# A change to a kernel

A Trainium2 kernel in raw Bass. Each change is traced through the code before it is run; then its result is given, and at the end why.

## The inputs

From the reference program:

~~~python
kernel_name = 'mk_xattn_ffn_d1_seqx_r4_4c352e'
~~~

The reference program's inputs, by name, type and shape:

~~~text
x: float32 [4, 512, 512]
ctx_1024: float32 [4, 512, 256]
L0_xattn_Wq: float32 [128, 256]
L0_xattn_bq: float32 [128]
L0_xattn_Wk: float32 [128, 256]
L0_xattn_bk: float32 [128]
L0_ffn_W_up: float32 [512, 512]
L0_ffn_W_down: float32 [512, 512]
L0_ffn_W_gate: float32 [8, 512]
L0_ffn_W_expert: float32 [512, 512]
~~~

## The kernel

This version passes the check below. Parts that the changes do not touch are left out, as marked.

~~~python
from contextlib import ExitStack
import concourse.bass as bass
from concourse import mybir
ALU = mybir.AluOpType
ACT = mybir.ActivationFunctionType
AX = mybir.AxisListType
F32 = mybir.dt.float32
PART = mybir.dt.float16
P = 128
W_SCALE = 2.0**4
EPS = 1e-5
def build(nc, x, xT, ctxT, WqkbT, WupT, WdownT, Wexpg, out):
    B, _, LT, D = x.shape
    KT = D // P
    L = LT * P
    CT = ctxT.shape[2]
    H = (WqkbT.shape[1] - 2) // (2 * CT)
    E = Wexpg.shape[1] // KT - D
    A_SCALE = float(D)
    assert D == L and H == P and E == 8 and B == 4 and LT == 4 and CT == 2
    es = ExitStack()
    def sb(name, shape, dt=F32):
        return es.enter_context(nc.sbuf_tensor(name, shape, dt))
    def bank(name):
        return es.enter_context(nc.psum_tensor(name, [P, 512], F32))
    def sem(name):
        return es.enter_context(nc.semaphore(name))
    with es:
        x_sb = sb("x_sb", [P, LT, D])
        xT_sb = sb("xT_sb", [P, KT, L])
        xT_hi = sb("xT_hi", [P, KT, L], PART)
        xT_lo = sb("xT_lo", [P, KT, L], PART)
        ctx_sb = [sb(f"ctx_sb{i}", [P, CT, L]) for i in range(2)]
        ctx_hi = [sb(f"ctx_hi{i}", [P, CT, L], PART) for i in range(2)]
        ctx_lo = [sb(f"ctx_lo{i}", [P, CT, L], PART) for i in range(2)]
# ... lines 36 to 43 left out
        yT = sb("yT", [P, 2 * KT, L], PART)
# ... lines 45 to 50 left out
        wqk_hi = sb("wqk_hi", [P, CT, 2, H], PART)
        wqk_lo = sb("wqk_lo", [P, CT, 2, H], PART)
# ... lines 53 to 55 left out
        wexp = wexpg[:, 0:KT * D].rearrange("p (k d) -> p k d", k=KT)
        wgate = wexpg[:, KT * D:KT * (D + E)].rearrange("p (k e) -> p k e", k=KT)
        wexp_hi = sb("wexp_hi", [P, KT, D], PART)
        wexp_lo = sb("wexp_lo", [P, KT, D], PART)
# ... lines 60 to 94 left out
        ctx_in = [sem(f"ctx_in{i}") for i in range(2)]
        xT0b_in = sem("xT0b_in")
        x_in, xT_in = sem("x_in"), sem("xT_in")
        wqk_in = sem("wqk_in")
        wup_in, wexp_in, wdown_in = sem("wup_in"), sem("wexp_in"), sem("wdown_in")
        out_stored = [sem(f"out_stored{t}") for t in range(LT)]
        zeros_ready, constants_ready = sem("zeros_ready"), sem("constants_ready")
        bias_ready = sem("bias_ready")
        wqk_hi_ready, wqk_split = sem("wqk_hi_ready"), sem("wqk_split")
        wgate_scaled, wgate_hi_ready, wgate_split = sem("wgate_scaled"), sem("wgate_hi_ready"), sem("wgate_split")
        wexp_scaled, wexp_hi_ready, wexp_split = sem("wexp_scaled"), sem("wexp_hi_ready"), sem("wexp_split")
        wup_hi_ready, wup_split = sem("wup_hi_ready"), sem("wup_split")
        wdown_scaled, wdown_hi_ready, wdown_split = sem("wdown_scaled"), sem("wdown_hi_ready"), sem("wdown_split")
        ctx0a_hi_ready, ctx0b_hi_ready, ctx1_hi_ready = (
            sem("ctx0a_hi_ready"), sem("ctx0b_hi_ready"), sem("ctx1_hi_ready"))
        ctx_hi_ready, ctx_split = sem("ctx_hi_ready"), sem("ctx_split")
        xT0b_hi_ready = sem("xT0b_hi_ready")
        xT_hi_ready, xT_split = sem("xT_hi_ready"), sem("xT_split")
        proj0_ready, proj_ready = sem("proj0_ready"), sem("proj_ready")
        qk0_hi_ready, qk0_split = sem("qk0_hi_ready"), sem("qk0_split")
        qk_hi_ready, qk_split = sem("qk_hi_ready"), sem("qk_split")
        energy_ready = sem("energy_ready")
        max_ready, neg_max_ready = sem("max_ready"), sem("neg_max_ready")
# ... lines 118 to 125 left out
        mix_ready = sem("mix_ready")
# ... lines 127 to 138 left out
        expert_ready, base_ready = sem("expert_ready"), sem("base_ready")
        up_ready, hT_hi_ready, hT_split = sem("up_ready"), sem("hT_hi_ready"), sem("hT_split")
        down_ready, out_ready = sem("down_ready"), sem("out_ready")
        def proj_bank(b, i):
            return big[i] if b == 0 else big[6 + i] if b == 1 else big[4 + i]
        def energy_bank(b, m):
            return big[m] if b == 0 and m >= 2 else big[4 + m]
        def turned_bank(m):
            return big[4 + m % 2]
        def low(t):
            return big[t]
        def high(t):
            return big[4 + t]
        gate_bank = big[3]
        first_parts = ((1, slice(0, L), proj_bank(0, 1)), (0, slice(0, P), big[3]), (0, slice(P, L), proj_bank(0, 0)))
        TURNED_Y = 2
        def nth_sent(b, t):
            return b * LT + t + 1 - TURNED_Y
        def times_sent(b, t):
            return b + (t >= TURNED_Y)
        halves = (slice(0, KT // 2), slice(KT // 2, KT))
        def down_parts(b, t):
            if b == B - 1 and t == LT - 1:
                return (slice(0, D // 2), high(t)), (slice(D // 2, D // 2 + P), low(0)), (slice(D - P, D), low(1))
            return ((slice(0, D), high(t)),)
        block = es.enter_context(nc.Block())
        @block.sync
        def _(sp):
            def load_ctx(b):
                if b >= 2:
                    sp.wait_ge(ctx_split, (b - 1) * CT)
                sp.dma_start(ctx_sb[b % 2][:], ctxT[b]).then_inc(ctx_in[b % 2], 16)
            def load_x(b):
                if b >= 1:
                    sp.wait_ge(x2_ready, b * LT)
                sp.dma_start(x_sb[:], x[b]).then_inc(x_in, 16)
            def load_xT(b):
                sp.wait_ge(xT_split, b * 2)
                sp.dma_start(xT_sb[:], xT[b]).then_inc(xT_in, 16)
            def turn_attn(b):
                sp.wait_ge(mix_ready, b * LT)
                for m in range(KT):
                    sp.wait_ge(attn_split, (b - 1) * KT + m + 1)
                    sp.dma_start_transpose(attnT[:, :, m * P:(m + 1) * P], attn[:, m, :]).then_inc(attnT_in, 16)
            def turn_y(b):
                if b >= 1:
                    sp.wait_ge(expert_ready, b * LT)
                for t in range(LT) if b >= 1 else range(TURNED_Y, LT):
                    sp.wait_ge(y_split, nth_sent(b, t))
                    sp.dma_start_transpose(yT[:, :, t * P:(t + 1) * P], y_hl[:, t, :]).then_inc(yT_in[t], 16)
            def store(b, tiles):
                for t in tiles:
                    for h, (cols, _) in enumerate(down_parts(b, t)):
                        sp.wait_ge(out_ready, b * LT + t + h + 1)
                        sp.dma_start(out[b, :, t, cols], base[:, t, cols]).then_inc(out_stored[t], 16)
            sp.dma_start(wqkb[:], WqkbT).then_inc(wqk_in, 16)
            load_ctx(1)
            sp.dma_start(xT_sb[:, halves[0], :], xT[0][:, halves[0], :]).then_inc(xT_in, 16)
            sp.dma_start(xT_sb[:, halves[1], :], xT[0][:, halves[1], :]).then_inc(xT0b_in, 16)
            load_x(0)
            sp.dma_start(wexpg[:], Wexpg).then_inc(wexp_in, 16)
            sp.dma_start(wup[:], WupT).then_inc(wup_in, 16)
            load_xT(1)
            sp.dma_start(wdown[:], WdownT).then_inc(wdown_in, 16)
            for b in range(B - 1):
                turn_y(b)
                load_x(b + 1)
                if b + 2 < B:
                    load_ctx(b + 2)
                turn_attn(b + 1)
                if b + 2 < B:
                    load_xT(b + 2)
                store(b, (0, 1, 2, 3) if b < B - 2 else (0, 1))
            turn_y(B - 1)
            store(B - 2, (2, 3))
            store(B - 1, (0, 1, 2, 3))
            for t in range(LT):
                sp.wait_ge(out_stored[t], (B + 2 * (t == LT - 1)) * 16)
        @block.tensor
        def _(pe):
            def product(bank_out, lhs_hi, lhs_lo, rhs_hi, rhs_lo, n):
                for k in range(n):
                    pe.matmul(bank_out, lhs_hi(k), rhs_hi(k), start=(k == 0), stop=False)
                    pe.matmul(bank_out, lhs_hi(k), rhs_lo(k), start=False, stop=False)
                    mm = pe.matmul(bank_out, lhs_lo(k), rhs_hi(k), start=False, stop=(k == n - 1))
                return mm
            def project(b):
                pe.wait_ge(ctx_split, b * CT + CT)
                hi, lo = ctx_hi[b % 2], ctx_lo[b % 2]
                for i in range(2):
                    pe.wait_ge(out_ready, (b - 2) * LT + i + 1)
                    product(proj_bank(b, i)[:], lambda c: wqk_hi[:, c, i, :], lambda c: wqk_lo[:, c, i, :],
                            lambda c: hi[:, c, :], lambda c: lo[:, c, :], CT).then_inc(proj_ready, 1)
            def project_second_high(i):
                pe.wait_ge(ctx1_hi_ready, 1)
                for c in range(CT):
                    pe.matmul(proj_bank(1, i)[:], wqk_hi[:, c, i, :], ctx_hi[1][:, c, :], start=(c == 0), stop=False)
                    pe.matmul(proj_bank(1, i)[:], wqk_lo[:, c, i, :], ctx_hi[1][:, c, :], start=False, stop=False)
            def project_second_low():
                pe.wait_ge(ctx_split, 2 * CT)
                for i in range(2):
                    for c in range(CT):
                        mm = pe.matmul(proj_bank(1, i)[:], wqk_hi[:, c, i, :], ctx_lo[1][:, c, :],
                                       start=False, stop=(c == CT - 1))
                    mm.then_inc(proj_ready, 1)
            def energies(b, tiles):
                pe.wait_ge(qk_split, b * 2)
                for m in tiles:
                    if b == 1:
                        pe.wait_ge(turned_split, KT)
                    else:
                        pe.wait_ge(out_ready, (b - 2) * LT + m + 1)
                    rows = slice(m * P, m * P + P)
                    product(energy_bank(b, m)[:], lambda k: qk_hi[:, 0, rows], lambda k: qk_lo[:, 0, rows],
                            lambda k: qk_hi[:, 1, :], lambda k: qk_lo[:, 1, :], 1).then_inc(energy_ready, 1)
            def project_first():
                def part(n, w, x, c, first=False, last=False):
                    i, cols, to = first_parts[n]
                    return pe.matmul(to[:, cols], w[:, c, i, :], x[:, c, cols], start=first, stop=last)
                hi, lo = ctx_hi[0], ctx_lo[0]
                pe.wait_ge(ctx0a_hi_ready, 1)
                pe.wait_ge(wqk_hi_ready, 1)
                for n in range(3):
                    part(n, wqk_hi, hi, 0, first=True)
                pe.wait_ge(ctx0b_hi_ready, 1)
                part(0, wqk_hi, hi, 1)
                pe.wait_ge(wqk_split, 1)
                for c in range(CT):
                    part(0, wqk_lo, hi, c)
                for n in (1, 2):
                    part(n, wqk_hi, hi, 1)
                pe.wait_ge(ctx_split, 1)
                part(0, wqk_hi, lo, 0)
                for n in (1, 2):
                    part(n, wqk_lo, hi, 0)
                pe.wait_ge(ctx_split, CT)
                part(0, wqk_hi, lo, 1, last=True).then_inc(proj0_ready, 1)
                for n in (1, 2):
                    part(n, wqk_lo, hi, 1)
                    part(n, wqk_hi, lo, 0)
                    part(n, wqk_hi, lo, 1, last=True).then_inc(proj0_ready, 1)
            def energies_first():
                def high_part(m):
                    pe.matmul(energy_bank(0, m)[:], qk_hi[:, 0, m * P:m * P + P], qk_hi[:, 1, :], start=True, stop=False)
                def low_parts(m):
                    rows = slice(m * P, m * P + P)
                    pe.matmul(energy_bank(0, m)[:], qk_hi[:, 0, rows], qk_lo[:, 1, :], start=False, stop=False)
                    pe.matmul(energy_bank(0, m)[:], qk_lo[:, 0, rows], qk_hi[:, 1, :],
                              start=False, stop=True).then_inc(energy_ready, 1)
                pe.wait_ge(qk0_hi_ready, 2)
                high_part(0)
                pe.wait_ge(qk0_split, 2)
                low_parts(0)
                pe.wait_ge(qk0_hi_ready, 3)
                for m in range(1, KT):
                    high_part(m)
                pe.wait_ge(qk0_split, 3)
                for m in range(1, KT):
                    low_parts(m)
            def turn_first(m):
                pe.wait_ge(attn_ready, m + 1)
                if m >= 2:
                    pe.wait_ge(turned_split, m - 1)
                for k in range(KT):
                    mm = pe.transpose(turned_bank(m)[:, k * P:(k + 1) * P], ex[:, m, k * P:(k + 1) * P], identity[:])
                mm.then_inc(turned_ready, 1)
            def turn_y_first(t):
                pe.wait_ge(y_ready, t + 1)
                for k in range(KT):
                    mm = pe.transpose(low(t)[:, k * P:(k + 1) * P], y[:, t, k * P:(k + 1) * P], identity[:])
                mm.then_inc(y_turned, 1)
            def mix_product(t, cols):
                rows = slice(t * P, t * P + P)
                return product(low(t)[:, cols], lambda k: xT_hi[:, k, rows], lambda k: xT_lo[:, k, rows],
                               lambda k: attnT[:, k, cols], lambda k: attnT[:, KT + k, cols], KT)
            def mix_first(tiles):
                pe.wait_ge(turned_split, KT)
                for t in tiles:
                    mix_product(t, slice(2 * P, D)).then_inc(mix_ready, 1)
            def mix(b, tiles):
                pe.wait_ge(attnT_in, b * KT * 16)
                pe.wait_ge(xT_split, b * 2 + 2)
                for t in tiles:
                    pe.wait_ge(base_ready, (b - 1) * LT + t + 1)
                    mix_product(t, slice(0, D)).then_inc(mix_ready, 1)
            def expert(b, tiles):
                if b == 0:
                    pe.wait_ge(wexp_split, KT)
                for t in tiles:
                    if times_sent(b, t):
                        pe.wait_ge(yT_in[t], times_sent(b, t) * 16)
                    else:
                        pe.wait_ge(y_turned_split, t + 1)
                    pe.wait_ge(x2_ready, b * LT + t + 1)
                    if t == LT - 1:
                        pe.wait_ge(logits_ready, b + 1)
                    rows = slice(t * P, t * P + P)
                    product(low(t)[:], lambda k: yT[:, k, rows], lambda k: yT[:, KT + k, rows],
                            lambda k: wexp_hi[:, k, :], lambda k: wexp_lo[:, k, :], KT).then_inc(expert_ready, 1)
            def gates(b, tiles):
                if b == 0:
                    pe.wait_ge(wgate_split, 1)
                pe.wait_ge(x2_ready, b * LT + LT)
                if tiles[-1] == LT - 1:
                    pe.wait_ge(yT_in[LT - 1], times_sent(b, LT - 1) * 16)
                for t in tiles:
                    rows = slice(t * P, t * P + P)
                    g = gate_bank[:, t * 2 * E:(t + 1) * 2 * E]
                    for k in range(KT):
                        pe.matmul(g, yT[:, k, rows], wgate_hl[:, k, :, :].rearrange("p a e -> p (a e)"),
                                  start=(k == 0), stop=False)
                        mm = pe.matmul(g[:, 0:E], yT[:, KT + k, rows], wgate_hl[:, k, 0, :],
                                       start=False, stop=(k == KT - 1))
                if tiles[-1] == LT - 1:
                    mm.then_inc(gate_ready, 1)
            def up(b):
                if b == 0:
                    pe.wait_ge(wup_split, KT)
                for f in range(KT):
                    if b < B - 1:
                        pe.wait_ge(exp_ready, (b + 1) * KT + f + 1)
                    else:
                        pe.wait_ge(out_ready, (b - 1) * LT + f + 1)
                    rows = slice(f * P, f * P + P)
                    product(high(f)[:], lambda k: wup_hi[:, k, rows], lambda k: wup_lo[:, k, rows],
                            lambda k: yT[:, k, :], lambda k: yT[:, KT + k, :], KT).then_inc(up_ready, 1)
            def down(b, tiles):
                if b == 0:
                    pe.wait_ge(wdown_split, KT)
                pe.wait_ge(hT_split, b * KT + KT)
                for t in tiles:
                    rows = slice(t * P, t * P + P)
                    for cols, to in down_parts(b, t):
                        if to is low(0):
                            pe.wait_ge(base_ready, b * LT + 1)
                        elif to is low(1):
                            pe.wait_ge(base_ready, b * LT + 2)
                        product(to[:, cols], lambda k: hT_hi[:, k, rows], lambda k: hT_lo[:, k, rows],
                                lambda k: wdown_hi[:, k, cols], lambda k: wdown_lo[:, k, cols], KT).then_inc(down_ready, 1)
            def keep_warm(bank_out, n):
                for _ in range(n):
                    pe.matmul(bank_out[:], zeros[:, 0:P], zeros[:], start=True, stop=True)
            pe.wait_ge(zeros_ready, 1)
            keep_warm(high(0), 10)
            project_first()
            project_second_high(0)
            energies_first()
            project_second_high(1)
            pe.wait_ge(constants_ready, 2)
            turn_first(0)
            project_second_low()
            pe.wait_ge(xT_hi_ready, 1)
            pe.wait_ge(xT0b_hi_ready, 1)
            pe.wait_ge(turned_hi_ready, 1)
            for t in range(2):
                for k in range(KT):
                    pe.matmul(low(t)[:, 0:P], xT_hi[:, k, t * P:(t + 1) * P], attnT[:, k, 0:P], start=(k == 0), stop=False)
            turn_first(1)
            pe.wait_ge(turned_split, 1)
            for t in range(2):
                for k in range(KT):
                    pe.matmul(low(t)[:, 0:P], xT_hi[:, k, t * P:(t + 1) * P], attnT[:, KT + k, 0:P], start=False, stop=False)
            pe.wait_ge(xT_split, 2)
            for t in range(2):
# ... lines 403 to 447 left out
        def _(act):
            def ctx_high(b):
                act.wait_ge(ctx_in[b % 2], 16 * (b // 2 + 1))
                if b == 2:
                    act.wait_ge(proj0_ready, 3)
                else:
                    act.wait_ge(proj_ready, (b - 2) * 2)
                nc.scalar.copy(ctx_hi[b % 2][:], ctx_sb[b % 2][:]).then_inc(ctx_hi_ready, 1)
            def xT_high(b):
                act.wait_ge(xT_in, b * 16 + 16)
                if b >= 1:
                    act.wait_ge(mix_ready, b * LT)
                for h in halves if b >= 1 else halves[:1]:
                    nc.scalar.copy(xT_hi[:, h, :], xT_sb[:, h, :]).then_inc(xT_hi_ready, 1)
            def qk_high_first():
                for n, (i, cols, at) in enumerate(first_parts):
                    act.wait_ge(proj0_ready, n + 1)
                    nc.scalar.activation(qk_hi[:, i, cols], at[:, cols], ACT.Identity,
                                         bias=bias_scaled[:, i:i + 1]).then_inc(qk0_hi_ready, 1)
            def qk_high(b):
                act.wait_ge(energy_ready, b * KT)
                for i in range(2):
                    act.wait_ge(proj_ready, (b - 1) * 2 + i + 1)
                    nc.scalar.activation(qk_hi[:, i, :], proj_bank(b, i)[:], ACT.Identity,
                                         bias=bias_scaled[:, i:i + 1]).then_inc(qk_hi_ready, 1)
            def exps(b, m):
                act.wait_ge(neg_max_ready, b * KT + m + 1)
                if b == 1:
                    act.wait_ge(turned_ready, m + 1)
                if b >= 2:
                    act.wait_ge(attn_split, (b - 2) * KT + m + 1)
                nc.scalar.activation(ex[:, m, :], energy_bank(b, m)[:], ACT.Exp, bias=neg_max[:, b, m:m + 1],
                                     scale=1 / W_SCALE**2, accum_out=row_sum[:, b, m:m + 1]).then_inc(exp_ready, 1)
            def normalize_first(m):
                act.wait_ge(row_inv_ready, m + 1)
                nc.scalar.mul(ex[:, m, :], ex[:, m, :], row_inv[:, 0, m:m + 1]).then_inc(attn_ready, 1)
            def turned_high(m):
                act.wait_ge(turned_ready, m + 1)
                nc.scalar.mul(attnT[:, 0:KT, m * P:(m + 1) * P], turned_bank(m)[:].rearrange("p (k c) -> p k c", k=KT),
                              A_SCALE).then_inc(turned_hi_ready, 1)
            def attn_high(b, m):
                act.wait_ge(row_scale_ready, b)
                if b >= 2:
                    act.wait_ge(attnT_in, (b - 1) * KT * 16)
                nc.scalar.mul(attn[:, m, 0:D], ex[:, m, :], row_scale[:, b, m:m + 1]).then_inc(attn_hi_ready, 1)
            def centre(b, t):
                n = b * LT + t
                act.wait_ge(var2_ready, 2 * n + 2)
                nc.scalar.activation(x2[:, t, :], x2[:, t, :], ACT.Identity, bias=neg_mean2[:, b, t:t + 1]).then_inc(x2_centred, 1)
                act.wait_ge(x2_centred, n + 1)
                act.wait_ge(rstd2_ready, n + 1)
            def norm_first(t):
                centre(0, t)
                nc.scalar.mul(y[:, t, :], x2[:, t, :], rstd2[:, 0, t:t + 1]).then_inc(y_ready, 1)
            def norm(b, t):
                centre(b, t)
                if b >= 1 and times_sent(b - 1, t):
                    act.wait_ge(yT_in[t], times_sent(b - 1, t) * 16)
                nc.scalar.mul(y_hl[:, t, 0:D], x2[:, t, :], rstd2[:, b, t:t + 1]).then_inc(y_hi_ready, 1)
            def y_turned_high(t):
                act.wait_ge(y_turned, t + 1)
                nc.scalar.copy(yT[:, 0:KT, t * P:(t + 1) * P],
                               low(t)[:].rearrange("p (k c) -> p k c", k=KT)).then_inc(y_turned_hi, 1)
            def shift_x2(b, t):
                act.wait_ge(shift2_ready, b + 1)
                if times_sent(b, t):
                    act.wait_ge(y_split, nth_sent(b, t))
                nc.scalar.activation(x2[:, t, :], x2[:, t, :], ACT.Identity, bias=shift2[:, b, t:t + 1]).then_inc(x2_shifted, 1)
            def gate_exp(b):
                act.wait_ge(top_diff_ready, b + 1)
                nc.scalar.activation(top_exp[:, b, :, :], top_diff[:, b, :, :], ACT.Exp,
                                     scale=1 / W_SCALE).then_inc(top_exp_ready, 1)
            def relu_high(b, f):
                act.wait_ge(up_ready, b * KT + f + 1)
                if b >= 1:
                    act.wait_ge(down_ready, b * LT)
                nc.scalar.activation(hT_hi[:, f, :], high(f)[:], ACT.Relu).then_inc(hT_hi_ready, 1)
            def weight_scale(arrived, w, scaled):
                act.wait_ge(arrived, 16)
                nc.scalar.mul(w, w, W_SCALE).then_inc(scaled, 1)
            def weight_high(arrived, hi, w, ready):
                act.wait_ge(arrived, 16)
                nc.scalar.mul(hi, w, W_SCALE).then_inc(ready, 1)
            def weight_round(scaled, n, hi, w, ready):
                act.wait_ge(scaled, n)
                nc.scalar.copy(hi, w).then_inc(ready, 1)
            nc.scalar.dma_start(ctx_sb[0][:], ctxT[0]).then_inc(ctx_in[0], 16)
            act.wait_ge(wqk_in, 16)
            nc.scalar.mul(wqk_hi[:], wqk, W_SCALE).then_inc(wqk_hi_ready, 1)
            nc.scalar.mul(bias_scaled[:], bias, W_SCALE).then_inc(bias_ready, 1)
            act.wait_ge(ctx_in[0], 16)
            nc.scalar.copy(ctx_hi[0][:, 1, :], ctx_sb[0][:, 1, :]).then_inc(ctx0b_hi_ready, 1)
            act.wait_ge(bias_ready, 1)
            qk_high_first()
            xT_high(0)
            exps(0, 0)
            normalize_first(0)
            exps(0, 1)
            turned_high(0)
            normalize_first(1)
            exps(0, 2)
            turned_high(1)
            exps(0, 3)
# ... lines 551 to 554 left out
            qk_high(1)
            weight_round(wexp_scaled, 1, wexp_hi[:, 0, :], wexp[:, 0, :], wexp_hi_ready)
            weight_round(wexp_scaled, 2, wexp_hi[:, 1, :], wexp[:, 1, :], wexp_hi_ready)
            weight_round(wexp_scaled, KT, wexp_hi[:, halves[1], :], wexp[:, halves[1], :], wexp_hi_ready)
# ... lines 559 to 600 left out
        def _(dve):
            def qk_low_first():
                for n, (i, cols, at) in enumerate(first_parts):
                    dve.wait_ge(qk0_hi_ready, n + 1)
                    nc.vector.scalar_tensor_tensor(out=qk_lo[:, i, cols], in0=at[:, cols],
                                                   scalar=bias_scaled[:, i:i + 1], in1=qk_hi[:, i, cols],
                                                   op0=ALU.add, op1=ALU.subtract).then_inc(qk0_split, 1)
            def qk_low(b):
                for i in range(2):
                    dve.wait_ge(qk_hi_ready, (b - 1) * 2 + i + 1)
                    nc.vector.scalar_tensor_tensor(out=qk_lo[:, i, :], in0=proj_bank(b, i)[:],
                                                   scalar=bias_scaled[:, i:i + 1], in1=qk_hi[:, i, :],
                                                   op0=ALU.add, op1=ALU.subtract).then_inc(qk_split, 1)
            def maxima(b, m):
                dve.wait_ge(energy_ready, b * KT + m + 1)
                nc.vector.tensor_reduce(row_max[:, b, m:m + 1], energy_bank(b, m)[:], AX.X, ALU.max).then_inc(max_ready, 1)
                dve.wait_ge(max_ready, b * KT + m + 1)
                nc.vector.tensor_scalar(neg_max[:, b, m:m + 1], row_max[:, b, m:m + 1], -1 / W_SCALE**2, None,
                                        ALU.mult).then_inc(neg_max_ready, 1)
            def inverse_first(m):
                dve.wait_ge(exp_ready, m + 1)
                nc.vector.reciprocal(row_inv[:, 0, m:m + 1], row_sum[:, 0, m:m + 1]).then_inc(row_inv_ready, 1)
            def inverse_sums(b):
                dve.wait_ge(exp_ready, b * KT + KT)
                nc.vector.reciprocal(row_inv[:, b, :], row_sum[:, b, :]).then_inc(row_inv_ready, 1)
                dve.wait_ge(row_inv_ready, KT + b)
                nc.vector.tensor_scalar(row_scale[:, b, :], row_inv[:, b, :], A_SCALE, None,
                                        ALU.mult).then_inc(row_scale_ready, 1)
            def turned_low(m):
                dve.wait_ge(turned_hi_ready, m + 1)
                cols = slice(m * P, (m + 1) * P)
                nc.vector.scalar_tensor_tensor(out=attnT[:, KT:2 * KT, cols],
                                               in0=turned_bank(m)[:].rearrange("p (k c) -> p k c", k=KT),
                                               scalar=A_SCALE, in1=attnT[:, 0:KT, cols],
                                               op0=ALU.mult, op1=ALU.subtract).then_inc(turned_split, 1)
            def attn_low(b, m):
                dve.wait_ge(attn_hi_ready, (b - 1) * KT + m + 1)
                nc.vector.scalar_tensor_tensor(out=attn[:, m, D:2 * D], in0=ex[:, m, :], scalar=row_scale[:, b, m:m + 1],
                                               in1=attn[:, m, 0:D], op0=ALU.mult, op1=ALU.subtract).then_inc(attn_split, 1)
            def statistics1(b, tiles):
                dve.wait_ge(x_in, b * 16 + 16)
                for t in tiles:
                    nc.vector.bn_stats(stats1[:, b, t, :], x_sb[:, t, :]).then_inc(stats1_ready, 1)
            def variance1(b):
                for t in range(LT):
                    dve.wait_ge(stats1_ready, b * LT + t + 1)
                    nc.vector.bn_aggr(mean_var1[:, b, t, :], stats1[:, b, t, :]).then_inc(mean1_ready, 1)
                dve.wait_ge(mean1_ready, b * LT + LT)
                nc.vector.tensor_scalar(var1[:, b, :], mean_var1[:, b, :, 1], EPS, A_SCALE**2,
                                        ALU.add, ALU.mult).then_inc(var1_ready, 1)
                nc.vector.tensor_scalar(neg_mean1[:, b, :], mean_var1[:, b, :, 0], -A_SCALE, None,
                                        ALU.mult).then_inc(var1_ready, 1)
            def residual(b, t):
                n = b * LT + t + 1
                dve.wait_ge(mix_ready, n)
                if t == 0:
                    dve.wait_ge(rstd1_ready, b + 1)
# ... lines 658 to 670 left out
            def y_low(b, t):
                dve.wait_ge(y_hi_ready, nth_sent(b, t))
                nc.vector.scalar_tensor_tensor(out=y_hl[:, t, D:2 * D], in0=x2[:, t, :], scalar=rstd2[:, b, t:t + 1],
                                               in1=y_hl[:, t, 0:D], op0=ALU.mult, op1=ALU.subtract).then_inc(y_split, 1)
            def y_turned_low(t):
                dve.wait_ge(y_turned_hi, t + 1)
                cols = slice(t * P, (t + 1) * P)
                nc.vector.tensor_tensor(yT[:, KT:2 * KT, cols], low(t)[:].rearrange("p (k c) -> p k c", k=KT),
                                        yT[:, 0:KT, cols], ALU.subtract).then_inc(y_turned_split, 1)
            def weight_low(hi_ready, lo, w, hi, ready):
                dve.wait_ge(hi_ready, 1)
                for k in range(KT):
                    nc.vector.scalar_tensor_tensor(out=lo[:, k, :], in0=w[:, k, :], scalar=W_SCALE, in1=hi[:, k, :],
                                                   op0=ALU.mult, op1=ALU.subtract).then_inc(ready, 1)
            def gate_top(b):
                dve.wait_ge(gate_ready, b + 1)
                nc.vector.tensor_reduce(logits[:, b, :, :], gate_bank[:, 0:LT * 2 * E].rearrange("p (t a e) -> p t e a", t=LT, a=2),
                                        AX.X, ALU.add).then_inc(logits_ready, 1)
                dve.wait_ge(logits_ready, b + 1)
                for t in range(LT):
                    nc.vector.max(top[:, b, t, :], logits[:, b, t, :]).then_inc(top_ready, 1)
                dve.wait_ge(top_ready, b * LT + LT)
                nc.vector.tensor_tensor(top_diff[:, b, :, :], top[:, b, :, 0:2], top[:, b, :, 0:1].to_broadcast([P, LT, 2]),
                                        ALU.subtract).then_inc(top_diff_ready, 1)
            def gate_route(b):
                dve.wait_ge(top_exp_ready, b + 1)
                nc.vector.tensor_reduce(top_sum[:, b, :], top_exp[:, b, :, :], AX.X, ALU.add).then_inc(top_sum_ready, 1)
                dve.wait_ge(top_sum_ready, b + 1)
                nc.vector.reciprocal(top_inv[:, b, :], top_sum[:, b, :]).then_inc(top_inv_ready, 1)
                dve.wait_ge(top_inv_ready, b + 1)
                nc.vector.scalar_tensor_tensor(out=top_prob[:, b, :, :], in0=top_exp[:, b, :, :], scalar=1 / W_SCALE,
                                               in1=top_inv[:, b, :].unsqueeze(2).to_broadcast([P, LT, 2]),
                                               op0=ALU.mult, op1=ALU.mult).then_inc(top_prob_ready, 1)
                dve.wait_ge(top_prob_ready, b + 1)
                nc.vector.tensor_reduce(route[:, b, :], top_prob[:, b, :, :], AX.X, ALU.add).then_inc(route_ready, 1)
            def add_expert(b, t):
                dve.wait_ge(route_ready, b + 1)
                dve.wait_ge(expert_ready, b * LT + t + 1)
                dve.wait_ge(x2_shifted, b * LT + t + 1)
                if b >= 1:
                    dve.wait_ge(out_stored[t], b * 16)
                nc.vector.scalar_tensor_tensor(out=base[:, t, :], in0=low(t)[:], scalar=route[:, b, t:t + 1], in1=x2[:, t, :],
                                               op0=ALU.mult, op1=ALU.add).then_inc(base_ready, 1)
            def relu_low(b, f):
                dve.wait_ge(hT_hi_ready, b * KT + f + 1)
                nc.vector.scalar_tensor_tensor(out=hT_lo[:, f, :], in0=high(f)[:], scalar=0.0, in1=hT_hi[:, f, :],
                                               op0=ALU.max, op1=ALU.subtract).then_inc(hT_split, 1)
            def finish(b, t):
                dve.wait_ge(base_ready, b * LT + t + 1)
                for h, (cols, to) in enumerate(down_parts(b, t)):
                    dve.wait_ge(down_ready, b * LT + t + h + 1)
                    nc.vector.scalar_tensor_tensor(out=base[:, t, cols], in0=to[:, cols], scalar=1 / W_SCALE**2,
                                                   in1=base[:, t, cols], op0=ALU.mult, op1=ALU.add).then_inc(out_ready, 1)
            nc.vector.memset(zeros[:], 0.0).then_inc(zeros_ready, 1)
            dve.wait_ge(ctx_in[0], 16)
            nc.vector.tensor_copy(ctx_hi[0][:, 0, :], ctx_sb[0][:, 0, :]).then_inc(ctx0a_hi_ready, 1)
            dve.wait_ge(wqk_hi_ready, 1)
            nc.vector.scalar_tensor_tensor(out=wqk_lo[:], in0=wqk, scalar=W_SCALE, in1=wqk_hi[:],
                                           op0=ALU.mult, op1=ALU.subtract).then_inc(wqk_split, 1)
            dve.wait_ge(ctx0a_hi_ready, 1)
            nc.vector.tensor_tensor(ctx_lo[0][:, 0, :], ctx_sb[0][:, 0, :], ctx_hi[0][:, 0, :], ALU.subtract).then_inc(ctx_split, 1)
            dve.wait_ge(ctx0b_hi_ready, 1)
            nc.vector.tensor_tensor(ctx_lo[0][:, 1, :], ctx_sb[0][:, 1, :], ctx_hi[0][:, 1, :], ALU.subtract).then_inc(ctx_split, 1)
            dve.wait_ge(ctx_in[1], 16)
            nc.vector.tensor_copy(ctx_hi[1][:], ctx_sb[1][:]).then_inc(ctx1_hi_ready, 1)
            dve.wait_ge(bias_ready, 1)
            qk_low_first()
            maxima(0, 0)
            dve.wait_ge(xT0b_in, 16)
            nc.vector.tensor_copy(xT_hi[:, halves[1], :], xT_sb[:, halves[1], :]).then_inc(xT0b_hi_ready, 1)
            inverse_first(0)
            maxima(0, 1)
            maxima(0, 2)
            inverse_first(1)
            maxima(0, 3)
            turned_low(0)
            statistics1(0, (0,))
            inverse_first(2)
            turned_low(1)
            inverse_first(3)
            statistics1(0, (1, 2, 3))
# ... lines 752 to 761 left out
            for b in range(B):
# ... lines 763 to 805 left out
                if b != B - 2:
                    finish(b, 2)
                    finish(b, 3)
        @block.gpsimd
        def _(pool):
            nc.gpsimd.memset(identity[:], 0.0).then_inc(constants_ready, 1)
            pool.wait_ge(constants_ready, 1)
            nc.gpsimd.affine_select(out=identity[:], in_=identity[:], compare_op=ALU.not_equal, fill=1.0, base=0,
                                    pattern=[[-1, P]], channel_multiplier=1).then_inc(constants_ready, 1)
            nc.gpsimd.memset(minus_half[:], -0.5).then_inc(constants_ready, 1)
            pool.wait_ge(constants_ready, 3)
            def ctx_low(b, tiles):
                if b == 1:
                    pool.wait_ge(ctx1_hi_ready, 1)
                else:
                    pool.wait_ge(ctx_hi_ready, b - 1)
                for c in tiles:
                    nc.gpsimd.tensor_tensor(ctx_lo[b % 2][:, c, :], ctx_sb[b % 2][:, c, :], ctx_hi[b % 2][:, c, :],
                                            ALU.subtract).then_inc(ctx_split, 1)
            def xT_low(b):
                for h, half in enumerate(halves):
                    if b == 0:
                        pool.wait_ge(xT0b_hi_ready, 1)
                        pool.wait_ge(xT_hi_ready, 1)
                    else:
                        pool.wait_ge(xT_hi_ready, b * 2 + h)
                    nc.gpsimd.tensor_tensor(xT_lo[:, half, :], xT_sb[:, half, :], xT_hi[:, half, :],
                                            ALU.subtract).then_inc(xT_split, 1)
            def power1(b):
                pool.wait_ge(var1_ready, b * 2 + 2)
                nc.gpsimd.tensor_tensor(rstd1[:, b, :], var1[:, b, :], minus_half[:], ALU.pow).then_inc(rstd1_ready, 1)
                pool.wait_ge(rstd1_ready, b + 1)
                nc.gpsimd.tensor_tensor(shift1[:, b, :], neg_mean1[:, b, :], rstd1[:, b, :], ALU.mult).then_inc(shift1_ready, 1)
            def power2(b, t):
                n = b * LT + t + 1
                pool.wait_ge(var2_ready, 2 * n - 1)
                nc.gpsimd.tensor_tensor(rstd2[:, b, t:t + 1], var2[:, b, t:t + 1], minus_half[:, 0:1], ALU.pow).then_inc(rstd2_ready, 1)
            def total_shift(b):
                pool.wait_ge(shift1_ready, b + 1)
                pool.wait_ge(var2_ready, 2 * (b * LT + LT))
                nc.gpsimd.tensor_tensor(shift2[:, b, :], shift1[:, b, :], neg_mean2[:, b, :], ALU.subtract).then_inc(shift2_ready, 1)
            def weight_scale(arrived, w, tiles, scaled):
                pool.wait_ge(arrived, 16)
                for k in tiles:
                    nc.gpsimd.tensor_scalar(w[:, k, :], w[:, k, :], W_SCALE, None, ALU.mult).then_inc(scaled, 1)
            def weight_low(hi_ready, n, lo, w, hi, tiles, ready):
                pool.wait_ge(hi_ready, n)
                for k in tiles:
                    nc.gpsimd.tensor_tensor(lo[:, k, :], w[:, k, :], hi[:, k, :], ALU.subtract).then_inc(ready, 1)
            ctx_low(1, range(CT))
            xT_low(0)
            weight_scale(wexp_in, wexp, range(KT), wexp_scaled)
            power1(0)
            weight_low(wexp_hi_ready, 2, wexp_lo, wexp, wexp_hi, (0, 1), wexp_split)
            power2(0, 0)
            weight_low(wexp_hi_ready, 3, wexp_lo, wexp, wexp_hi, (2,), wexp_split)
            power2(0, 1)
            weight_low(wexp_hi_ready, 3, wexp_lo, wexp, wexp_hi, (3,), wexp_split)
            power2(0, 2)
            pool.wait_ge(wgate_hi_ready, 1)
            nc.gpsimd.tensor_tensor(wgate_hl[:, :, 1, :], wgate, wgate_hl[:, :, 0, :], ALU.subtract).then_inc(wgate_split, 1)
            power2(0, 3)
            total_shift(0)
            weight_scale(wdown_in, wdown, range(KT), wdown_scaled)
            weight_low(wdown_hi_ready, 1, wdown_lo, wdown, wdown_hi, range(KT), wdown_split)
            for b in range(1, B):
                xT_low(b)
                power1(b)
                if b + 1 < B:
                    ctx_low(b + 1, range(CT))
                for t in range(LT):
                    power2(b, t)
                total_shift(b)
def kernel(**inputs):
    import numpy as np
    import concourse.bacc as bacc
    from concourse.bass_utils import run_bass_kernel_spmd
    def tiled(a, rows, cols):
        return np.ascontiguousarray(a.reshape(rows, P, cols).transpose(1, 0, 2))
    x = np.asarray(inputs["x"])
    ctx = np.asarray(inputs["ctx_1024"])
    B, L, D = x.shape
    C = ctx.shape[2]
# ... lines 889 to 893 left out
        "ctxT": np.stack([tiled(ctx[b].T, C // P, L) for b in range(B)]),
# ... lines 895 to 904 left out
    args = [nc.dram_tensor(f"in_{name}", a.shape, mybir.dt.from_np(a.dtype), kind="ExternalInput").ap()
            for name, a in arrays.items()]
    args.append(nc.dram_tensor("out", (B, P, L // P, D), F32, kind="ExternalOutput").ap())
# ... lines 908 to 912 left out
~~~

## The check

Each version is built for the chip and then run in the instruction-level simulator with its race detector on. The run must end, and the outputs must be finite and agree with the reference within bounds. A version can fail by a data race, a semaphore race, a deadlock, NaN or inf, wrong values, a read of memory that it has not written, or a refusal by the build. The simulator fills memory that was never written with NaN and refuses most reads of bytes that still belong to an earlier tile.

## Change 1, to the kernel above

~~~diff
--- before.py
+++ after.py
@@ -105,10 +105,9 @@
         wexp_scaled, wexp_hi_ready, wexp_split = sem("wexp_scaled"), sem("wexp_hi_ready"), sem("wexp_split")
         wup_hi_ready, wup_split = sem("wup_hi_ready"), sem("wup_split")
         wdown_scaled, wdown_hi_ready, wdown_split = sem("wdown_scaled"), sem("wdown_hi_ready"), sem("wdown_split")
-        ctx0a_hi_ready, ctx0b_hi_ready, ctx1_hi_ready = (
-            sem("ctx0a_hi_ready"), sem("ctx0b_hi_ready"), sem("ctx1_hi_ready"))
+        ctx0a_hi_ready, ctx0b_hi_ready = sem("ctx0a_hi_ready"), sem("ctx0b_hi_ready")
+        ctx1a_hi_ready, ctx1b_hi_ready = sem("ctx1a_hi_ready"), sem("ctx1b_hi_ready")
         ctx_hi_ready, ctx_split = sem("ctx_hi_ready"), sem("ctx_split")
-        xT0b_hi_ready = sem("xT0b_hi_ready")
         xT_hi_ready, xT_split = sem("xT_hi_ready"), sem("xT_split")
         proj0_ready, proj_ready = sem("proj0_ready"), sem("proj_ready")
         qk0_hi_ready, qk0_split = sem("qk0_hi_ready"), sem("qk0_split")
@@ -192,6 +191,7 @@
                         sp.wait_ge(out_ready, b * LT + t + h + 1)
                         sp.dma_start(out[b, :, t, cols], base[:, t, cols]).then_inc(out_stored[t], 16)
             sp.dma_start(wqkb[:], WqkbT).then_inc(wqk_in, 16)
+            load_ctx(0)
             load_ctx(1)
             sp.dma_start(xT_sb[:, halves[0], :], xT[0][:, halves[0], :]).then_inc(xT_in, 16)
             sp.dma_start(xT_sb[:, halves[1], :], xT[0][:, halves[1], :]).then_inc(xT0b_in, 16)
@@ -229,11 +229,12 @@
                     pe.wait_ge(out_ready, (b - 2) * LT + i + 1)
                     product(proj_bank(b, i)[:], lambda c: wqk_hi[:, c, i, :], lambda c: wqk_lo[:, c, i, :],
                             lambda c: hi[:, c, :], lambda c: lo[:, c, :], CT).then_inc(proj_ready, 1)
-            def project_second_high(i):
-                pe.wait_ge(ctx1_hi_ready, 1)
+            def project_second_high():
                 for c in range(CT):
-                    pe.matmul(proj_bank(1, i)[:], wqk_hi[:, c, i, :], ctx_hi[1][:, c, :], start=(c == 0), stop=False)
-                    pe.matmul(proj_bank(1, i)[:], wqk_lo[:, c, i, :], ctx_hi[1][:, c, :], start=False, stop=False)
+                    pe.wait_ge((ctx1a_hi_ready, ctx1b_hi_ready)[c], 1)
+                    for i in range(2):
+                        pe.matmul(proj_bank(1, i)[:], wqk_hi[:, c, i, :], ctx_hi[1][:, c, :], start=(c == 0), stop=False)
+                        pe.matmul(proj_bank(1, i)[:], wqk_lo[:, c, i, :], ctx_hi[1][:, c, :], start=False, stop=False)
             def project_second_low():
                 pe.wait_ge(ctx_split, 2 * CT)
                 for i in range(2):
@@ -258,22 +259,21 @@
                 hi, lo = ctx_hi[0], ctx_lo[0]
                 pe.wait_ge(ctx0a_hi_ready, 1)
                 pe.wait_ge(wqk_hi_ready, 1)
-                for n in range(3):
-                    part(n, wqk_hi, hi, 0, first=True)
+                part(0, wqk_hi, hi, 0, first=True)
+                pe.wait_ge(wqk_split, 1)
+                part(0, wqk_lo, hi, 0)
                 pe.wait_ge(ctx0b_hi_ready, 1)
                 part(0, wqk_hi, hi, 1)
-                pe.wait_ge(wqk_split, 1)
-                for c in range(CT):
-                    part(0, wqk_lo, hi, c)
+                part(0, wqk_lo, hi, 1)
                 for n in (1, 2):
-                    part(n, wqk_hi, hi, 1)
+                    part(n, wqk_hi, hi, 0, first=True)
                 pe.wait_ge(ctx_split, 1)
                 part(0, wqk_hi, lo, 0)
-                for n in (1, 2):
-                    part(n, wqk_lo, hi, 0)
                 pe.wait_ge(ctx_split, CT)
                 part(0, wqk_hi, lo, 1, last=True).then_inc(proj0_ready, 1)
                 for n in (1, 2):
+                    part(n, wqk_lo, hi, 0)
+                    part(n, wqk_hi, hi, 1)
                     part(n, wqk_lo, hi, 1)
                     part(n, wqk_hi, lo, 0)
                     part(n, wqk_hi, lo, 1, last=True).then_inc(proj0_ready, 1)
@@ -322,8 +322,6 @@
                     pe.wait_ge(base_ready, (b - 1) * LT + t + 1)
                     mix_product(t, slice(0, D)).then_inc(mix_ready, 1)
             def expert(b, tiles):
-                if b == 0:
-                    pe.wait_ge(wexp_split, KT)
                 for t in tiles:
                     if times_sent(b, t):
                         pe.wait_ge(yT_in[t], times_sent(b, t) * 16)
@@ -333,6 +331,14 @@
                     if t == LT - 1:
                         pe.wait_ge(logits_ready, b + 1)
                     rows = slice(t * P, t * P + P)
+                    if b == 0 and t == 0:
+                        for k in range(KT):
+                            pe.matmul(low(t)[:], yT[:, KT + k, rows], wexp_hi[:, k, :], start=(k == 0), stop=False)
+                            pe.matmul(low(t)[:], yT[:, k, rows], wexp_hi[:, k, :], start=False, stop=False)
+                            pe.wait_ge(wexp_split, k + 1)
+                            mm = pe.matmul(low(t)[:], yT[:, k, rows], wexp_lo[:, k, :], start=False, stop=(k == KT - 1))
+                        mm.then_inc(expert_ready, 1)
+                        continue
                     product(low(t)[:], lambda k: yT[:, k, rows], lambda k: yT[:, KT + k, rows],
                             lambda k: wexp_hi[:, k, :], lambda k: wexp_lo[:, k, :], KT).then_inc(expert_ready, 1)
             def gates(b, tiles):
@@ -381,14 +387,12 @@
             pe.wait_ge(zeros_ready, 1)
             keep_warm(high(0), 10)
             project_first()
-            project_second_high(0)
             energies_first()
-            project_second_high(1)
+            project_second_high()
             pe.wait_ge(constants_ready, 2)
             turn_first(0)
             project_second_low()
-            pe.wait_ge(xT_hi_ready, 1)
-            pe.wait_ge(xT0b_hi_ready, 1)
+            pe.wait_ge(xT_hi_ready, 2)
             pe.wait_ge(turned_hi_ready, 1)
             for t in range(2):
                 for k in range(KT):
@@ -455,10 +459,12 @@
                 nc.scalar.copy(ctx_hi[b % 2][:], ctx_sb[b % 2][:]).then_inc(ctx_hi_ready, 1)
             def xT_high(b):
                 act.wait_ge(xT_in, b * 16 + 16)
-                if b >= 1:
-                    act.wait_ge(mix_ready, b * LT)
-                for h in halves if b >= 1 else halves[:1]:
+                act.wait_ge(mix_ready, b * LT)
+                for h in halves:
                     nc.scalar.copy(xT_hi[:, h, :], xT_sb[:, h, :]).then_inc(xT_hi_ready, 1)
+            def xT_first_high(n):
+                act.wait_ge((xT_in, xT0b_in)[n], 16)
+                nc.scalar.copy(xT_hi[:, halves[n], :], xT_sb[:, halves[n], :]).then_inc(xT_hi_ready, 1)
             def qk_high_first():
                 for n, (i, cols, at) in enumerate(first_parts):
                     act.wait_ge(proj0_ready, n + 1)
@@ -531,7 +537,6 @@
             def weight_round(scaled, n, hi, w, ready):
                 act.wait_ge(scaled, n)
                 nc.scalar.copy(hi, w).then_inc(ready, 1)
-            nc.scalar.dma_start(ctx_sb[0][:], ctxT[0]).then_inc(ctx_in[0], 16)
             act.wait_ge(wqk_in, 16)
             nc.scalar.mul(wqk_hi[:], wqk, W_SCALE).then_inc(wqk_hi_ready, 1)
             nc.scalar.mul(bias_scaled[:], bias, W_SCALE).then_inc(bias_ready, 1)
@@ -539,8 +544,11 @@
             nc.scalar.copy(ctx_hi[0][:, 1, :], ctx_sb[0][:, 1, :]).then_inc(ctx0b_hi_ready, 1)
             act.wait_ge(bias_ready, 1)
             qk_high_first()
-            xT_high(0)
+            act.wait_ge(ctx_in[1], 16)
+            nc.scalar.copy(ctx_hi[1][:, 1, :], ctx_sb[1][:, 1, :]).then_inc(ctx1b_hi_ready, 1)
+            xT_first_high(0)
             exps(0, 0)
+            xT_first_high(1)
             normalize_first(0)
             exps(0, 1)
             turned_high(0)
@@ -722,27 +730,23 @@
                     nc.vector.scalar_tensor_tensor(out=base[:, t, cols], in0=to[:, cols], scalar=1 / W_SCALE**2,
                                                    in1=base[:, t, cols], op0=ALU.mult, op1=ALU.add).then_inc(out_ready, 1)
             nc.vector.memset(zeros[:], 0.0).then_inc(zeros_ready, 1)
-            dve.wait_ge(ctx_in[0], 16)
-            nc.vector.tensor_copy(ctx_hi[0][:, 0, :], ctx_sb[0][:, 0, :]).then_inc(ctx0a_hi_ready, 1)
             dve.wait_ge(wqk_hi_ready, 1)
             nc.vector.scalar_tensor_tensor(out=wqk_lo[:], in0=wqk, scalar=W_SCALE, in1=wqk_hi[:],
                                            op0=ALU.mult, op1=ALU.subtract).then_inc(wqk_split, 1)
+            dve.wait_ge(ctx_in[0], 16)
+            nc.vector.tensor_copy(ctx_hi[0][:, 0, :], ctx_sb[0][:, 0, :]).then_inc(ctx0a_hi_ready, 1)
             dve.wait_ge(ctx0a_hi_ready, 1)
             nc.vector.tensor_tensor(ctx_lo[0][:, 0, :], ctx_sb[0][:, 0, :], ctx_hi[0][:, 0, :], ALU.subtract).then_inc(ctx_split, 1)
             dve.wait_ge(ctx0b_hi_ready, 1)
             nc.vector.tensor_tensor(ctx_lo[0][:, 1, :], ctx_sb[0][:, 1, :], ctx_hi[0][:, 1, :], ALU.subtract).then_inc(ctx_split, 1)
-            dve.wait_ge(ctx_in[1], 16)
-            nc.vector.tensor_copy(ctx_hi[1][:], ctx_sb[1][:]).then_inc(ctx1_hi_ready, 1)
             dve.wait_ge(bias_ready, 1)
             qk_low_first()
             maxima(0, 0)
-            dve.wait_ge(xT0b_in, 16)
-            nc.vector.tensor_copy(xT_hi[:, halves[1], :], xT_sb[:, halves[1], :]).then_inc(xT0b_hi_ready, 1)
+            maxima(0, 1)
             inverse_first(0)
-            maxima(0, 1)
             maxima(0, 2)
+            maxima(0, 3)
             inverse_first(1)
-            maxima(0, 3)
             turned_low(0)
             statistics1(0, (0,))
             inverse_first(2)
@@ -815,20 +819,16 @@
             nc.gpsimd.memset(minus_half[:], -0.5).then_inc(constants_ready, 1)
             pool.wait_ge(constants_ready, 3)
             def ctx_low(b, tiles):
-                if b == 1:
-                    pool.wait_ge(ctx1_hi_ready, 1)
-                else:
+                if b >= 2:
                     pool.wait_ge(ctx_hi_ready, b - 1)
                 for c in tiles:
+                    if b == 1:
+                        pool.wait_ge((ctx1a_hi_ready, ctx1b_hi_ready)[c], 1)
                     nc.gpsimd.tensor_tensor(ctx_lo[b % 2][:, c, :], ctx_sb[b % 2][:, c, :], ctx_hi[b % 2][:, c, :],
                                             ALU.subtract).then_inc(ctx_split, 1)
             def xT_low(b):
                 for h, half in enumerate(halves):
-                    if b == 0:
-                        pool.wait_ge(xT0b_hi_ready, 1)
-                        pool.wait_ge(xT_hi_ready, 1)
-                    else:
-                        pool.wait_ge(xT_hi_ready, b * 2 + h)
+                    pool.wait_ge(xT_hi_ready, b * 2 + h + 1)
                     nc.gpsimd.tensor_tensor(xT_lo[:, half, :], xT_sb[:, half, :], xT_hi[:, half, :],
                                             ALU.subtract).then_inc(xT_split, 1)
             def power1(b):
@@ -852,16 +852,20 @@
                 pool.wait_ge(hi_ready, n)
                 for k in tiles:
                     nc.gpsimd.tensor_tensor(lo[:, k, :], w[:, k, :], hi[:, k, :], ALU.subtract).then_inc(ready, 1)
+            pool.wait_ge(ctx_in[1], 16)
+            nc.gpsimd.tensor_copy(ctx_hi[1][:, 0, :], ctx_sb[1][:, 0, :]).then_inc(ctx1a_hi_ready, 1)
             ctx_low(1, range(CT))
             xT_low(0)
-            weight_scale(wexp_in, wexp, range(KT), wexp_scaled)
+            weight_scale(wexp_in, wexp, (0, 1, 2), wexp_scaled)
             power1(0)
-            weight_low(wexp_hi_ready, 2, wexp_lo, wexp, wexp_hi, (0, 1), wexp_split)
+            weight_scale(wexp_in, wexp, (3,), wexp_scaled)
+            weight_low(wexp_hi_ready, 1, wexp_lo, wexp, wexp_hi, (0,), wexp_split)
             power2(0, 0)
+            weight_low(wexp_hi_ready, 2, wexp_lo, wexp, wexp_hi, (1,), wexp_split)
+            power2(0, 1)
             weight_low(wexp_hi_ready, 3, wexp_lo, wexp, wexp_hi, (2,), wexp_split)
-            power2(0, 1)
+            power2(0, 2)
             weight_low(wexp_hi_ready, 3, wexp_lo, wexp, wexp_hi, (3,), wexp_split)
-            power2(0, 2)
             pool.wait_ge(wgate_hi_ready, 1)
             nc.gpsimd.tensor_tensor(wgate_hl[:, :, 1, :], wgate, wgate_hl[:, :, 0, :], ALU.subtract).then_inc(wgate_split, 1)
             power2(0, 3)
~~~

### Trace

1. The hunks in order.
   - Semaphores: `ctx1_hi_ready` becomes `ctx1a_hi_ready` and `ctx1b_hi_ready`; `xT0b_hi_ready` is removed.
   - SP: `load_ctx(0)` is added; it fills `ctx_sb[0]` and raises `ctx_in[0]`.
   - PE `project_second_high`: one call over both c and i, big[6] and big[7].
   - PE `project_first`: reordered parts in big[1], big[3], big[0].
   - PE `expert`: for b=0, t=0 a per-k wait on `wexp_split`; big[0].
   - PE main: one call of `project_second_high` after `energies_first`; wait `xT_hi_ready` 2.
   - ACT: `xT_high` simplified, `xT_first_high` added, the DMA of ctx 0 removed, a copy into `ctx_hi[1][:, 1, :]` added.
   - DVE: wqk_lo moved first, the copies of `ctx_hi[1]` and of the second half of `xT_hi` removed, maxima and inverses reordered.
   - Pool: `ctx_low` and `xT_low` waits changed, a copy into `ctx_hi[1][:, 0, :]` added, the wexp scale and low work interleaved with `power1` and `power2`.

2. Loads of ctx. `load_ctx(0)` and `load_ctx(1)` skip the wait, since b < 2. `ctx_in[0]` reaches 16, then 32 from `load_ctx(2)`; `ctx_high(2)` waits for 16 * 2 = 32. The removed ACT DMA was the only other source of the first 16. The counts agree.

3. Does `project_first` still form every product? Part 0: hi·hi c0 with start, lo·hi c0, hi·hi c1, lo·hi c1, hi·lo c0, hi·lo c1 with stop: six. Parts 1 and 2: hi·hi c0 with start, then lo·hi c0, hi·hi c1, lo·hi c1, hi·lo c0, hi·lo c1 with stop: six. The three parts lie in three banks, so no start clears another part's bits. `wqk_lo` is read only after `pe.wait_ge(wqk_split, 1)`. DVE computes `wqk_lo` before it waits for `ctx_in[0]`, and neither waits on PE. No cycle here.

4. Who increments `ctx_split`? DVE does so twice for batch 0, after `ctx_lo[0][:, 0, :]` and `ctx_lo[0][:, 1, :]`. Pool does so for batch 1 and later in `ctx_low`. PE consumes it with `pe.wait_ge(ctx_split, 1)` before `part(0, wqk_hi, lo, 0)`, with `pe.wait_ge(ctx_split, CT)`, that is 2, before `part(0, wqk_hi, lo, 1, last=True)`, and with 2 * CT = 4 in `project_second_low`. SP waits for 2 in `load_ctx(2)`, which overwrites `ctx_sb[0]`.

5. What held Pool's increments back before? `ctx_low(1, ...)` waited on `ctx1_hi_ready`. DVE raised that from the copy issued after both of its `ctx_split` increments, on an engine whose queue is strict FIFO. Values 1 and 2 could only be DVE's, and 3 and 4 only Pool's.

6. What holds them now? Pool runs `pool.wait_ge(ctx_in[1], 16)`, then its own `tensor_copy(ctx_hi[1][:, 0, :], ...)` with `ctx1a_hi_ready`, then for c=0 `pool.wait_ge((ctx1a_hi_ready, ctx1b_hi_ready)[c], 1)`, and the subtraction increments `ctx_split`. That chain comes only from the ctx 1 DMA and Pool's constants. `load_ctx(1)` has no wait. No edge leads from a DVE `ctx_split` increment to Pool's first one.

7. Does some other edge order it? SP issues the ctx 0 DMA before the ctx 1 DMA, but the Trainium skill's page "DMA: Bandwidth & Descriptors" says completion is not FIFO per issuing engine. Even an earlier landing of ctx 0 would not show that DVE's subtractions are finished. DVE itself waits on `ctx0b_hi_ready` from ACT before its second increment. Pool waits for none of this.

8. For c=1 the order after PE's waits for 1 and 2 does hold. `ctx1b_hi_ready` comes from ACT after `qk_high_first`, which waits for `proj0_ready` 3. PE gives that only after its `ctx_split` waits for 1 and 2. The increment unordered against those waits is therefore exactly Pool's c=0 one.

9. A possible run: DVE's first increment gives 1, Pool's c=0 increment gives 2, and PE's wait for 2 passes. PE then reads `ctx_lo[0][:, 1, :]`, which DVE may not yet have written. Likewise Pool's increment alone can satisfy the wait for 1, ahead of `ctx_lo[0][:, 0, :]`. SP's wait for 2 can pass as well, though it sits late in its queue. Different sets of unordered increments can each meet one wait: that is a semaphore race. In the usual timing DVE may well come first, with the values right, but the ordering is absent on every schedule.

10. `project_second_high` now runs c outside i. Each of big[6] and big[7] starts at c=0 and takes four products; the low parts follow with stop at c=1. ctx1a comes from Pool and ctx1b from ACT, before each half's read. ACT's copy waits `ctx_in[1]`. This closes, with `ctx_hi[1]` written by two engines in disjoint halves.

11. xT counts. ACT raises `xT_hi_ready` to 1 and 2 in `xT_first_high(0)` and `(1)`, after `xT_in` and `xT0b_in`. Pool's `xT_low(0)` waits for 1 and 2, and `xT_low(1)` for 3 and 4. PE waits for 2. `xT_high(1)` waits `mix_ready` 4. The counts match.

12. DVE order. `maxima(0, 1)` to `maxima(0, 3)` need `energy_ready` 2 to 4, which PE produces in `energies_first` after `qk0_split` 3, without any exp. The earlier placement makes no cycle.

13. Expert at t=0 reads `wexp_hi[:, 0, :]` with no direct wait on `wexp_hi_ready`. It has waited for `y_turned_split` 1, which needs `y_turned_high(0)` on ACT. Its call site is left out, but if it comes after the three `weight_round` calls, ACT's FIFO covers all four slices. `wexp_lo[:, k, :]` is guarded by `pe.wait_ge(wexp_split, k + 1)`, from Pool in order k = 0 to 3. The products number three per k with start at k=0, which is right.

14. Does Pool's wexp interleaving deadlock? ACT's third round needs `wexp_scaled` 4, which now follows `power1(0)`, which needs `var1_ready` 2 from DVE's `variance1(0)`. Its call lies in left-out lines. Visible DVE work before them needs only earlier ACT work, so nothing printed closes a cycle.

15. Weighing. The product counts, banks and xT semaphores close. The fault that stands on every schedule is Pool's c=0 increment of `ctx_split`, unordered against DVE's two increments and PE's waits for 1 and 2. It is met very early, in `project_first`. The stale read of `ctx_lo[0]` is its possible consequence and ranks below it, as do the points resting on left-out lines. The forecast is a semaphore race on `ctx_split`.

Verdict before the run: it fails with a semaphore race (chance of passing: 5 in 100).

### Result

The version failed with a semaphore race.

~~~text
SemaphoreRace: Pool (I-2470) increments semaphore 134:ctx_split from 2 to 3 and is not ordered after PE (I-199)'s wait for it >= 1, which can be met by DVE (I-1827) (incremented it to 1) and also by this update: on hardware the wait may pass after either.
~~~

## Trying a fix

Steps 6 and 8 found this fault: Pool's c=0 increment, here `ctx_split` from 2 to 3, is unordered against PE's wait for 1, which DVE's increment to 1 can meet. Pool must first wait for both DVE increments; one wait before `ctx_low(1, range(CT))` keeps every count and the early copy.

~~~diff
--- before.py
+++ after.py
@@ -855,4 +855,5 @@
             pool.wait_ge(ctx_in[1], 16)
             nc.gpsimd.tensor_copy(ctx_hi[1][:, 0, :], ctx_sb[1][:, 0, :]).then_inc(ctx1a_hi_ready, 1)
+            pool.wait_ge(ctx_split, CT)
             ctx_low(1, range(CT))
             xT_low(0)
~~~

Only DVE can bring `ctx_split` to 2 before Pool passes the new wait, so Pool's increments follow those that PE's and SP's early waits count. DVE needs only early loads and ACT's `ctx0b_hi_ready`, none of which waits for Pool, so no cycle arises. The remaining risk is a second fault behind this one, most likely in `expert`, where `wexp_hi` is read before any direct wait and the ordering rests on left-out lines. Chance of passing: 84 in 100.

The patched version passed the check.

The run confirms that the shared count now passes the check; the patched version was not run on a chip. It cures the fault: Pool's increments follow both of DVE's. Pool's c=0 subtraction gives up its overlap with them; a separate counter for batch 0 would keep it. "DVE needs only early loads and ACT's `ctx0b_hi_ready`" is false: it also waits for ACT's `wqk_hi_ready`. The doubt about `expert` rested on left-out lines.

## Why change 1 failed

For a wait for at least a count, the message asks that an increment which the wait did not count be ordered after the wait. Order after the increments that it did count is also safe. The removed `ctx1_hi_ready` gave the second kind, and the new wait restores it.

A chip could be harmed (not run): with one DVE and one Pool increment, PE's wait for 2 passes and it may read `ctx_lo[0][:, 1, :]` unwritten. The Trainium skill's page "Trainium Architecture — The Big Picture" says that the engines run in parallel unless a semaphore stands between them.

The trace in hindsight. Steps 5 and 6 decided it, and step 8 correctly narrows it to the c=0 increment.

Step 9 is false in "SP's wait for 2 can pass as well". SP reaches `load_ctx(2)` only after `turn_y(0)` waits for `y_split` 1, `nth_sent(0, 2)`. Only DVE's `y_low` raises that, behind both subtractions in its FIFO, so the value already includes DVE's 2.

Step 14 is false in "Visible DVE work before them needs only earlier ACT work". `maxima` also waits for PE's `energy_ready`, and `statistics1` waits for the load counted by `x_in`.

Steps 13 and 14 rested on left-out call sites. The patched version keeps those lines, so its pass settles both doubts for the simulator only.

To carry over. When a producer's work moves to another engine, list every counting semaphore that it shares with others, and check that the removed wait was not what kept its increments behind the earlier producer's increments or the low-count waits on them.
